# A change to a kernel

A Trainium2 kernel in raw Bass. Each change is traced through the code before it is run; then its result is given, and at the end why.

## The inputs

From the reference program:

~~~python
kernel_name = 'mk_audio_tower_d1_tok_aud1d512_r4_067c72'
~~~

The reference program's inputs, by name, type and shape:

~~~text
x: float32 [32, 40000]
L0_ffn_Wq: float32 [512, 128]
L0_ffn_bq: float32 [512]
L0_ffn_ln_g: float32 [64]
L0_ffn_ln_b: float32 [64]
L0_ffn_keys0: float32 [64, 32]
L0_ffn_keys1: float32 [64, 32]
L0_ffn_expert_down: float32 [4096, 128]
L0_ffn_expert_up: float32 [4096, 128]
~~~

## The kernel

This version passes the check below. Parts that the changes do not touch are left out, as marked.

~~~python
from contextlib import ExitStack
import numpy as np
import concourse.bass as bass
from concourse import mybir
F32 = mybir.dt.float32
BF16 = mybir.dt.bfloat16
I32 = mybir.dt.int32
U32 = mybir.dt.uint32
ALU = mybir.AluOpType
ACT = mybir.ActivationFunctionType
AX = mybir.AxisListType
D = 128
B, LEN = 32, 40000
NF = LEN // D + 1
TAIL = LEN - (NF - 1) * D
PAIRS = B // 2
PT = 2 * NF
NT = 5
START = [0, 128, 256, 384, PT - 128]
NTILES = PAIRS * NT
CH = [(0, 128), (128, 128), (256, NF - 256)]
H, QD, HALF, KEYS, TOP = 8, 64, 32, 64, 16
CAND = [(0, 1, 16, 0), (1, 1, 8, 16), (2, 2, 5, 24), (4, 4, 3, 34), (8, 8, 1, 46)]
NC = 54
NC8 = 38
FOLD = [(slice(34, 38), 0, 12), (slice(38, 42), 0, 8), (slice(42, 46), 0, 4), (slice(50, 54), 0, 4),
        (slice(46, 50), 1, 4), (slice(32, 34), 1, 12)]
NX, NY = 32, 4
NS = 4
NG, NQ = 4, 32
PICKED = -1000.0
SHIFT = 64.0
BASE = 768.0
RSQRT_MAGIC = float(0x5F3759DF)
RING = [0, 1, 0, 1, 2]
F_USES = [
# ... lines 37 to 39 left out
READ = {"VAR": ("stat_full", 1, 1), "ST0": ("stdT_full", 2, 1), "ST1": ("stdT_full", 2, 2)}
for _b in range(2):
    READ[f"xT{_b}"] = ("xT_copied", 2, _b + 1)
    READ[f"hc{_b}"] = ("hcs_full", 2, _b + 1)
    READ[f"xnT{_b}"] = ("xnT_copied", 2, _b + 1)
    READ[f"O{_b}"] = ("h2c_full", 2, _b + 1)
    READ[f"VT{_b}"] = ("vt_full", 2, _b + 1)
    READ[f"hT{_b}"] = ("hidTn_full", 2, _b + 1)
    for _c in range(3):
# ... lines 49 to 51 left out
def ring_use(k, t):
    return 2 * k + t // 2 if t < NT - 1 else k
def after(eng, sem, value):
    if isinstance(value, int) and value <= 0:
        return
    eng.wait_ge(sem, value)
def exists(k, t, lag):
    return not isinstance(k, int) or 0 <= NT * k + t - lag < NTILES
def build(nc, x, Wq, bq, ln_g, ln_b, keys0, keys1, down, up, ident_d, dct_d, indc_d, sel_d, row8_d, sel3_d, out):
    h2_dram = nc.dram_tensor("h2_scratch", [B * NF, D], F32).ap()
    out_rows = out.rearrange("b f d -> (b f) d")
    ctx = ExitStack()
    with ctx:
        def sb(name, shape, dt=F32):
            return ctx.enter_context(nc.sbuf_tensor(name, shape, dt))
        def pb(name, shape):
            return ctx.enter_context(nc.psum_tensor(name, shape, F32))
        def sem(name):
            return ctx.enter_context(nc.semaphore(name))
# ... lines 71 to 74 left out
        indc = sb("indc", [128, 5, 40])
        cneg64 = sb("cneg64", [128, 1])
        cpick = sb("cpick", [128, 1])
        cquart = sb("cquart", [128, 1])
        cdig = sb("cdig", [128, NS])
        c15 = sb("c15", [128, 86])
        WcT = sb("WcT", [128, 512])
        WK = sb("WK", [128, 1024])
        bKs = sb("bKs", [81, 1024], BF16)
        WB = indc[:, 4, 24:40]
# ... lines 85 to 97 left out
        KB = sb("KB", [128, 256])
        DT = sb("DT", [128, 128])
# ... lines 100 to 102 left out
        hcs = sb("hcs", [128, 2, 3, D + 1])
        xns = sb("xns", [128, 2, 3, D + 1])
        xnT = xT
        E = sb("E", [128, 2, 3, NF])
        h2c = sb("h2c", [128, 2, 3, D])
        h2n = sb("h2n", [128, 2, 3, D])
        hid = sb("hid", [128, 2, 3, D])
        hidTn = sb("hidTn", [128, PT])
        hidT = sb("hidT", [128, NT, 128])
        sq = sb("sq", [128, 4, PT])
        statT = sb("statT", [40, PT])
        rden = sb("rden", [128, 6])
        ss = [sb(f"ss{i}", [128, 6]) for i in (1, 2)]
        root_x, root_xh, root_y, root_a = (sb(f"root_{w}", [128, 86]) for w in ("x", "xh", "y", "a"))
        sv = [root_x[:, 80:86], sb("sv2", [128, 6])]
        sxh = [root_xh[:, 80:86], sb("sxh2", [128, 6])]
        sy = [root_y[:, 80:86], sb("sy2", [128, 6])]
        n2, rn = root_x[:, 0:80], root_y[:, 0:80]
        sa = sb("sa", [128, 40])
        v3 = sb("v3", [128, 40])
        xh3 = sb("xh3", [128, 40])
        y3 = sb("y3", [128, 40])
# ... lines 125 to 157 left out
        alpha = sb("alpha", [128, 3, 2, 128, NQ], BF16)
        WD = sb("WD", [128, 3, 3 * NY, NQ])
        ws = sb("ws", [128, NY, NQ])
        GL = sb("GL", [128, NY, NT, NQ])
        G = sb("G", [128, NY, NQ])
# ... lines 163 to 189 left out
        SC = pb("SC", [128, 1024])
        U = pb("U", [128, 512])
        EB = pb("EB", [128, 512])
        STE = EB[:, 0:256]
        QB = [pb(f"QB{i}", [128, 512]) for i in range(2)]
        FO = QB[1][:, 384:512]
        FB = [pb(f"FB{i}", [128, 512]) for i in range(2)]
        names = """loaded head_loaded xin_zeroed zeroed wqT_full bmean_full wmean_full wcT_full bqc_in_full gbq_full bm_half bqT_full kss_part
            kseed_full knewton kn_full kbT_full dT_full weights_ready x_full xT_copied ss1_full sv1 seed1_full
            newton1 xn_full xnT_copied e_full rden_full h2c_full ss2_full sv2 seed2_full newton2 h2_full
            hid_full hidTn_full sq_full v3_full seed3_full newton3 std_full stdT_full hidT_full
            inner_full gelu_full gl_full hcs_full scores_full sraw_full eb_full
            halves_full vs_full cs_full idxf_full ci_full c2_full zexp_full m_full wexp_full zs_full
# ... lines 203 to 211 left out
        def f_use(name):
            bank = 0 if name in F_USES[0] else 1
            return bank, F_USES[bank].index(name)
        def f_claim(eng, name, j):
            b, i = f_use(name)
            what, per, at = READ[F_USES[b][i - 1]]
            after(eng, s[what], per * (j if i else j - 1) + at)
            return FB[b]
        def f_wait(eng, name, j):
            b, i = f_use(name)
            eng.wait_ge(f_full[b], len(F_USES[b]) * j + i + 1)
            return FB[b]
# ... lines 224 to 233 left out
            def pair(k, fronts):
                for t in range(NT):
                    for p in range(4):
                        slot(k, t, p)
                        if fronts > 0:
                            front(k + 1, t, p)
                        if fronts > 1 and t == NT - 1 and p >= 2:
                            front(k + 2, -1, p)
# ... lines 242 to 277 left out
            def front(j, t, p):
                if (t, p) == (2, 0):
                    if not isinstance(j, int) or j + 1 < PAIRS:
                        load_x(j + 1)
                if (t, p) in ((2, 1), (2, 2)):
                    b = p - 1
                    row = (2 * j + b) * NF
                    sp.wait_ge(s["h2_full"], 2 * j + b + 1)
                    sp.dma_start(h2_dram[bass.ds(row, 256), :].rearrange("(c p) d -> p c d", c=2),
                                 h2n[:, b, 0:2, :]).then_inc(h2_stored[b], 16)
                    sp.dma_start(h2_dram[bass.ds(row + 256, NF - 256), :],
                                 h2n[0:NF - 256, b, 2, :]).then_inc(h2_stored[b], 16)
# ... lines 290 to 316 left out
            def transposes(name, j, src, rows_done):
                b = int(name[-1])
                bank = f_claim(pe, name, j)
                rows_done()
                for c, (st, n) in enumerate(CH):
                    last = nc.tensor.transpose(bank[:, st:st + n], src[0:n, b, c, 0:D], ident[0:n, 0:n])
                last.then_inc(f_full[f_use(name)[0]], 1)
# ... lines 324 to 392 left out
            def inner(k):
                pe.wait_ge(s["sraw_full"], NT * k + NT)
                for y in range(NY):
                    at = 160 * y if y < 3 else 512
                    for g in range(NG):
                        w = DT[:, y:128:NY]
                        last = mm(SC[32 * g:32 * g + 32, at:at + 160], w, hidT[:, :, NQ * g:NQ * g + NQ], start=True, stop=True)
                last.then_inc(s["inner_full"], 1)
            def scores(k1, t1):
                pe.wait_ge(s["hidT_full"], k1 + 1)
                pe.wait_ge(s["stdT_full"], 2 * k1 + 2)
                after(pe, s["sraw_full"], NT * k1 + t1)
                after(pe, s["gelu_full"], k1)
                for half in range(2):
                    cols = slice(512 * half, 512 * half + 512)
                    mm(SC[:, cols], hidT[:, t1, :], WK[:, cols], start=True, stop=False)
                    last = mm(SC[:, cols], stdT[:, t1, :], bKs[:, cols], start=False, stop=True)
                last.then_inc(s["scores_full"], 1)
            def rows(src, eye, dst, end):
                for a in range(2):
                    last = mm(dst[:, 128 * a:128 * a + 128], src[:, 16 * a:16 * a + 16, :].rearrange("p c h -> p (c h)"),
                              eye[:], start=(a == 0), stop=False, skip_group_check=True)
                for i, (cells, a, row) in enumerate(FOLD):
                    w = H * (cells.stop - cells.start)
                    last = mm(dst[8 * row:8 * row + w, 128 * a:128 * a + 128],
                              src[:, cells, :].rearrange("p c h -> p (c h)"), eye[:], start=False,
                              stop=(end and i == len(FOLD) - 1), skip_group_check=True)
                return last
            def less(buf, i):
                return mm(U[:, 0:256], minusb[:], wp[:, buf, i, :], start=False, stop=(i == 1), skip_group_check=True)
# ... lines 423 to 505 left out
        def _(act):
            A = nc.scalar.activation
            def setup():
                act.wait_ge(s["kbT_full"], 1)
                A(KB[:], SC[:, 0:256], ACT.Copy).then_inc(s["weights_ready"], 1)
                act.wait_ge(s["dT_full"], 1)
                A(DT[:], QB[0][:, 0:128], ACT.Copy).then_inc(s["weights_ready"], 1)
                act.wait_ge(s["bqT_full"], 1)
                A(bqc[:], QB[1][:, 0:4], ACT.Copy).then_inc(s["weights_ready"], 1)
                A(identb[:], ident[:], ACT.Copy).then_inc(s["identb_full"], 1)
                A(minusb[:], ident[:], ACT.Copy, scale=-1.0).then_inc(s["identb_full"], 1)
                act.wait_ge(s["weights_ready"], 5)
                act.wait_ge(s["zeroed"], 2)
                A(sel3b[:].rearrange("p j n -> p (j n)"), sel3[:], ACT.Copy).then_inc(s["identb_full"], 1)
            def squares(dst, src, over, b, done):
                for c, (st, n) in enumerate(CH):
                    last = A(over[0:n, b, c, 0:D], src(c, n), ACT.Square, accum_out=dst[0:n, 3 * b + c:3 * b + c + 1])
                last.then_inc(done, 1)
                return last
            def front(j, t, p):
                if (t, p) == (-1, 3):
                    if j == 0:
                        act.wait_ge(s["zeroed"], 2)
                    for b in range(2):
                        bank = f_wait(act, f"xT{b}", j)
                        A(xT[:, NF * b:NF * b + NF], bank[:, 0:NF], ACT.Copy).then_inc(s["xT_copied"], 1)
                if (t, p) == (0, 0):
                    for b in range(2):
                        bank = f_wait(act, f"hc{b}", j)
                        squares(ss[0], lambda c, n: bank[0:n, 129 * c:129 * c + D], xns, b, s["ss1_full"])
                        after(act, s["h2c_full"], 2 * j + b - 1)
                        A(hcs[:, b, 0:2, :], bank[:, 0:258].rearrange("p (c d) -> p c d", c=2), ACT.Copy)
                        n = CH[2][1]
                        A(hcs[0:n, b, 2, :], bank[0:n, 258:387], ACT.Copy).then_inc(s["hcs_full"], 1)
                if (t, p) == (0, 2):
                    act.wait_ge(s["newton1"], 12 * j + 12)
                    act.wait_ge(s["hcs_full"], 2 * j + 2)
                    for b in range(2):
                        for c, (st, n) in enumerate(CH):
                            last = A(xns[0:n, b, c, 0:D], hcs[0:n, b, c, 0:D], ACT.Copy,
                                     scale=sy[0][0:n, 3 * b + c:3 * b + c + 1])
                        last.then_inc(s["xn_full"], 1)
                if (t, p) == (0, 3):
                    for b in range(2):
                        bank = f_wait(act, f"xnT{b}", j)
                        A(xnT[:, NF * b:NF * b + NF], bank[:, 0:NF], ACT.Copy).then_inc(s["xnT_copied"], 1)
                if (t, p) in ((0, 3), (1, 0)):
                    b = t
                    after(act, s["gl_full"], j - 1)
                    for c, (st, n) in enumerate(CH):
                        name = f"S{b}{c}"
                        bank = f_wait(act, name, j)
                        A(E[0:n, b, c, :], bank[0:n, 0:NF], ACT.Exp, bias=cneg64[0:n, :]).then_inc(s["e_full"], 1)
                if (t, p) == (2, 0):
                    for b in range(2):
                        act.wait_ge(s["h2c_full"], 2 * j + b + 1)
                        squares(ss[1], lambda c, n: h2c[0:n, b, c, :], hid, b, s["ss2_full"])
                    for b in range(2):
                        after(act, h2_stored[b], 32 * j)
                        for c, (st, n) in enumerate(CH):
                            last = A(h2n[0:n, b, c, :], h2c[0:n, b, c, :], ACT.Identity, bias=hcs[0:n, b, c, D:D + 1])
                        last.then_inc(s["h2_full"], 1)
                if (t, p) == (2, 1):
                    act.wait_ge(s["newton2"], 12 * j + 12)
                    for b in range(2):
                        for c, (st, n) in enumerate(CH):
# ... lines 572 to 574 left out
                if (t, p) == (2, 2):
                    for b in range(2):
                        bank = f_wait(act, f"hT{b}", j)
                        A(hidTn[:, NF * b:NF * b + NF], bank[:, 0:NF], ACT.Copy).then_inc(s["hidTn_full"], 1)
                if (t, p) in ((2, 2), (3, 0)):
                    b = t - 2
                    for c in range(4):
                        bank = f_wait(act, f"P{b}{c}", j)
                        A(sq[:, c, NF * b:NF * b + NF], bank[:, 0:NF], ACT.Square, bias=bqc[:, c:c + 1]
                          ).then_inc(s["sq_full"], 1)
                if (t, p) in ((2, 3), (3, 1)):
                    b = t - 2
                    bank = f_wait(act, f"VT{b}", j)
                    after(act, s["stat_full"], j)
                    A(statT[:, NF * b:NF * b + NF], bank[0:40, 0:NF], ACT.Copy).then_inc(s["vt_full"], 1)
                if (t, p) == (4, 0):
                    act.wait_ge(s["hidTn_full"], 2 * j + 2)
                    A(hidT[:, 0:4, :].rearrange("p t c -> p (t c)"), hidTn[:, 0:512], ACT.Copy)
                    A(hidT[:, 4, :], hidTn[:, START[4]:PT], ACT.Copy).then_inc(s["hidT_full"], 1)
                if (t, p) == (4, 0):
                    bank = f_wait(act, "ST0", j)
                    A(stdT[:, 0:4, :], bank[0:81, :].rearrange("p (t c) -> p t c", t=4), ACT.Copy).then_inc(s["stdT_full"], 1)
                    bank = f_wait(act, "ST1", j)
                    A(stdT[:, 4, :], bank[0:81, 0:128], ACT.Copy).then_inc(s["stdT_full"], 1)
            def slot(k, t, p):
                n = NT * k + t
                if p == 0 and exists(k, t, 2):
# ... lines 602 to 605 left out
                    after(act, s["y_full"], n - 2)
                    A(m[:], c2[:], ACT.Relu, scale=-1.0, bias=cpick[:]).then_inc(s["m_full"], 1)
                    after(act, s["wz_full"], n - 2)
                    A(wexp[:], cs[:, buf, :, :], ACT.Exp).then_inc(s["wexp_full"], 1)
# ... lines 610 to 620 left out
                if p == 0 and exists(k, t, 1):
                    buf = RING[(t - 1) % NT]
                    act.wait_ge(s["halves_full"], n)
                    after(act, s["ci_full"], n - 1)
                    A(idxf[:], idx[:, buf, :, :], ACT.Identity, bias=cquart[:]).then_inc(s["idxf_full"], 1)
                if p == 0 and exists(k, t, 3):
                    act.wait_ge(s["eb_full"], n - 2)
# ... lines 628 to 635 left out
                if p == 3 and t == NT - 1 and exists(k, 0, 0):
                    act.wait_ge(s["gelu_full"], k + 1)
                    after(act, s["g_full"], NT * k)
                    A(GL[:].rearrange("p y t q -> p (y t q)"), GLn, ACT.Copy).then_inc(s["gl_full"], 1)
                if p == 1 and exists(k, t, -1):
                    buf = RING[(t + 1) % NT]
                    act.wait_ge(s["scores_full"], n + 2)
                    after(act, s["halves_full"], n)
                    A(sraw[:, buf, :], SC[:], ACT.Copy).then_inc(s["sraw_full"], 1)
                if p == 1 and exists(k, t, 3):
                    act.wait_ge(s["rest1_full"], n - 2)
                    A(wp[:, RING[(t - 3) % NT], 1, :], U[:, 0:256], ACT.Copy).then_inc(s["w2_full"], 1)
                if p == 2 and exists(k, t, 3):
                    act.wait_ge(s["rest2_full"], n - 2)
                    A(wp[:, RING[(t - 3) % NT], 2, :], U[:, 0:256], ACT.Copy).then_inc(s["w3_full"], 1)
                if exists(k, t, 4):
                    act.wait_ge(s["quads_full"], 4 * (n - 4) + p + 1)
                if p == 3 and exists(k, t, 5):
                    buf = RING[t]
                    act.wait_ge(s["fo_full"], n - 4)
                    act.wait_ge(out_stored[buf], 16 * ring_use(k - 1, t) + 16)
                    A(ofin[:, buf, :], FO, ACT.Copy).then_inc(s["fin_full"], 1)
                if exists(k, t, 4):
                    if p == 0:
# ... lines 660 to 680 left out
        def _(pool):
            tt = nc.gpsimd.tensor_tensor
            def newton(y, xh, a, c, sem_, base):
                i = 0
                for r in range(3):
                    for o, p0, p1, op in ((a, y, y, ALU.mult), (a, a, xh, ALU.mult), (a, a, c, ALU.add), (y, y, a, ALU.mult)):
                        if i:
                            pool.wait_ge(sem_, base + i)
                        tt(o, p0, p1, op).then_inc(sem_, 1)
                        i += 1
            def setup():
                nc.gpsimd.memset(xin[:], 0.0).then_inc(s["xin_zeroed"], 1)
                nc.gpsimd.memset(ss[0][:], 1.0)
                nc.gpsimd.memset(ss[1][:], 1.0)
                nc.gpsimd.memset(c15[:], 1.5)
                nc.gpsimd.memset(one[:], 1.0)
                nc.gpsimd.memset(kp[:], 0.0).then_inc(s["zeroed"], 1)
                nc.gpsimd.memset(xns[:], 1.0)
                nc.gpsimd.memset(stdin[:], 0.0)
                nc.gpsimd.memset(Gd[:], 0.0)
                nc.gpsimd.memset(cneg64[:], -SHIFT)
                nc.gpsimd.memset(cpick[:], PICKED + 1.0)
                for c in range(NS):
                    nc.gpsimd.memset(cdig[:, c:c + 1], BASE - float(NY * NX // NS * c))
                nc.gpsimd.memset(cquart[:], -0.75).then_inc(s["zeroed"], 1)
                pool.wait_ge(s["zeroed"], 2)
                nc.gpsimd.memset(stdin[:, :, 0, :, 8:9], 1.0)
            def late(t, p):
                if (t, p) == (0, 1):
                    pool.wait_ge(s["kseed_full"], 1)
                    newton(ky[:], kxh[:], ka[:], c15[0:64, 0:2], s["knewton"], 0)
            def front(j, t, p):
                if (t, p) == (0, 2) and j == 0:
                    pool.wait_ge(s["seed1_full"], 1)
                    newton(sy[0][:], sxh[0][:], sa[:, 0:6], c15[:, 0:6], s["newton1"], 0)
                if (t, p) == (2, 0):
                    pool.wait_ge(s["seed2_full"], j + 1)
                    newton(sy[1][:], sxh[1][:], sa[:, 0:6], c15[:, 0:6], s["newton2"], 12 * j)
                if (t, p) == (3, 3):
                    pool.wait_ge(s["seed3_full"], j + 1)
                    newton(y3[:], xh3[:], sa[:], c15[:, 0:40], s["newton3"], 12 * j)
                    pool.wait_ge(s["newton3"], 12 * j + 12)
                    tt(std[:], v3[:], y3[:], ALU.mult).then_inc(s["std_steps"], 1)
                    def parts(i):
                        return stdin[:, :, i, :, 0:H]
                    def thrice(a):
                        return a.rearrange("p (t h) -> p t h", t=NT).unsqueeze(2).to_broadcast([128, NT, 3, H])
                    by_tile = "p (t h) -> p t h"
                    pool.wait_ge(s["std_steps"], 5 * j + 1)
                    tt(parts(0), thrice(std[:]), thrice(one[:]), ALU.mult).then_inc(s["std_steps"], 1)
                    pool.wait_ge(s["std_steps"], 5 * j + 2)
                    tt(sdr[:].rearrange(by_tile, t=NT), std[:].rearrange(by_tile, t=NT), parts(0)[:, :, 0, :],
                       ALU.subtract).then_inc(s["std_steps"], 1)
                    pool.wait_ge(s["std_steps"], 5 * j + 3)
                    tt(parts(1), thrice(sdr[:]), thrice(one[:]), ALU.mult).then_inc(s["std_steps"], 1)
                    pool.wait_ge(s["std_steps"], 5 * j + 4)
                    tt(sdr[:].rearrange(by_tile, t=NT), sdr[:].rearrange(by_tile, t=NT), parts(1)[:, :, 0, :],
                       ALU.subtract).then_inc(s["std_steps"], 1)
                    pool.wait_ge(s["std_steps"], 5 * j + 5)
                    tt(parts(2), thrice(sdr[:]), thrice(one[:]), ALU.mult).then_inc(s["std_full"], 1)
            def half_norms(j):
                def halves(a):
                    return a.rearrange("p (n a) -> p n a", a=2)
                def both(a):
                    return a.unsqueeze(2).to_broadcast([128, 40, 2])
                tt(halves(nB[:]), halves(nB[:]), both(std[:]), ALU.mult).then_inc(s["nrm_steps"], 1)
                tt(halves(nC[:]), both(v3[:]), C2[:].unsqueeze(1).to_broadcast([128, 40, 2]), ALU.mult
                   ).then_inc(s["nrm_steps"], 1)
                pool.wait_ge(s["nrm_steps"], 4 * j + 2)
                tt(nw[:], nA[:], nC[:], ALU.add).then_inc(s["nrm_steps"], 1)
                pool.wait_ge(s["nrm_steps"], 4 * j + 3)
                tt(n2[:], nw[:], nB[:], ALU.add).then_inc(s["nrm_steps"], 1)
            def cells(dst, v, done):
                halves = v.rearrange("p (h a) r -> p h a r", a=2)
                for i0, ni, nj, off in CAND:
                    by = "p (j i) h -> p h i j" if i0 == 4 else "p (i j) h -> p h i j"
                    o = dst[:, off:off + ni * nj, :].rearrange(by, i=ni)
                    a0 = halves[:, :, 0, i0:i0 + ni].unsqueeze(3).to_broadcast([128, H, ni, nj])
                    a1 = halves[:, :, 1, 0:nj].unsqueeze(2).to_broadcast([128, H, ni, nj])
                    last = tt(o, a0, a1, ALU.add)
                last.then_inc(done, 1)
            def slot(k, t, p):
                n = NT * k + t
                if p == 0 and exists(k, t, 5):
                    pool.wait_ge(s["wd_full"], 4 * (n - 4))
                    wd = WD[:, RING[t], :, :]
                    tt(ws[:], wd[:, 0:NY, :], wd[:, NY:2 * NY, :], ALU.add).then_inc(s["ws_steps"], 1)
                    pool.wait_ge(s["ws_steps"], 2 * (n - 5) + 1)
                    tt(ws[:], ws[:], wd[:, 2 * NY:3 * NY, :], ALU.add).then_inc(s["ws_steps"], 1)
# ... lines 770 to 815 left out
        def _(dve):
            V = nc.vector
            def seed(x_, xh, y, done):
                V.tensor_scalar(xh, x_, -0.5, None, ALU.mult)
                V.tensor_scalar(y.bitcast(I32), x_.bitcast(I32), -0.5, RSQRT_MAGIC, ALU.mult, ALU.add).then_inc(done, 1)
            def heads(ap, n=QD):
                return ap.rearrange("p (h q) -> p h q", q=n)
            def setup():
                dve.wait_ge(s["loaded"], 16 * 17)
                dve.wait_ge(s["zeroed"], 1)
                V.tensor_tensor(ksq[:], kin[:], kin[:], ALU.mult).then_inc(s["kss_part"], 1)
                dve.wait_ge(s["kss_part"], 1)
                V.tensor_reduce(kss[:], ksq[:], AX.X, ALU.add).then_inc(s["kss_part"], 1)
                dve.wait_ge(s["kss_part"], 2)
                V.tensor_scalar(kss[:], kss[:], 1e-24, None, ALU.max).then_inc(s["kss_part"], 1)
                dve.wait_ge(s["kss_part"], 3)
                seed(kss[:], kxh[:], ky[:], s["kseed_full"])
                V.tensor_reduce(bmean[:], heads(bqB[:]), AX.X, ALU.add).then_inc(s["bmean_full"], 1)
                dve.wait_ge(s["bmean_full"], 1)
                V.tensor_scalar(bmean[:], bmean[:], 1.0 / QD, None, ALU.mult).then_inc(s["bmean_full"], 1)
                dve.wait_ge(s["bmean_full"], 2)
                V.tensor_tensor(heads(bqB[:]), heads(bqB[:]), bmean[:].unsqueeze(2).to_broadcast([128, H, QD]),
                                ALU.subtract).then_inc(s["bqc_in_full"], 1)
                dve.wait_ge(s["bqc_in_full"], 1)
                V.tensor_tensor(heads(gbq[:]), heads(bqB[:]), gB[:].unsqueeze(1).to_broadcast([128, H, QD]),
                                ALU.mult).then_inc(s["gbq_full"], 1)
                V.tensor_tensor(heads(bm1[:]), heads(sel[:]), bB[0:9, :].unsqueeze(1).to_broadcast([9, H, QD]),
                                ALU.mult)
                dve.wait_ge(s["gbq_full"], 1)
                V.tensor_tensor(Bm[:], row8[:], gbq[0:9, :], ALU.mult).then_inc(s["bm_half"], 1)
                dve.wait_ge(s["bm_half"], 1)
                V.tensor_tensor(Bm[:], Bm[:], bm1[:], ALU.add).then_inc(s["weights_ready"], 1)
                dve.wait_ge(s["wqT_full"], 1)
                V.tensor_reduce(wmean[:], heads(U[:]), AX.X, ALU.add).then_inc(s["wmean_full"], 1)
                dve.wait_ge(s["wmean_full"], 1)
                V.tensor_scalar(wmean[:], wmean[:], 1.0 / QD, None, ALU.mult).then_inc(s["wmean_full"], 1)
                dve.wait_ge(s["wmean_full"], 2)
                V.tensor_tensor(heads(WcT[:]), heads(U[:]), wmean[:].unsqueeze(2).to_broadcast([128, H, QD]),
                                ALU.subtract).then_inc(s["wcT_full"], 1)
                dve.wait_ge(s["wcT_full"], 1)
                V.tensor_tensor(heads(WgT[:]), heads(WcT[:]), gB[:].unsqueeze(1).to_broadcast([128, H, QD]),
                                ALU.mult).then_inc(s["weights_ready"], 1)
                dve.wait_ge(s["knewton"], 12)
                for i in range(4):
                    V.tensor_scalar(kp[:, i, 32 * i:32 * i + 32], kin[:, i % 2, :], ky[:, i % 2:i % 2 + 1], None,
                                    ALU.mult).then_inc(s["kn_full"], 1)
            def row_mean(i, j):
                dve.wait_ge((s["ss1_full"], s["ss2_full"])[i], 2 * j + 2)
                V.tensor_scalar(sv[i][:], ss[i][:], 1.0 / D, 1e-5, ALU.mult, ALU.add).then_inc((s["sv1"], s["sv2"])[i], 1)
            def row_seed(i, j, done):
                row_mean(i, j)
                dve.wait_ge((s["sv1"], s["sv2"])[i], j + 1)
                seed(sv[i][:], sxh[i][:], sy[i][:], done)
            def front(j, t, p):
                if (t, p) == (0, 1) and j == 0:
                    row_seed(0, j, s["seed1_full"])
                if (t, p) == (1, 3):
                    for b in range(2):
                        bank = f_wait(dve, f"O{b}", j)
                        dve.wait_ge(s["hcs_full"], 2 * j + b + 1)
                        V.reciprocal(rden[:, 3 * b:3 * b + 2], bank[:, 128:258:129])
                        n = CH[2][1]
                        V.reciprocal(rden[0:n, 3 * b + 2:3 * b + 3], bank[0:n, 386:387]).then_inc(s["rden_full"], 1)
                        dve.wait_ge(s["rden_full"], 2 * j + b + 1)
                        for c, (st, n) in enumerate(CH):
                            last = V.scalar_tensor_tensor(out=h2c[0:n, b, c, :], in0=bank[0:n, 129 * c:129 * c + D],
                                                          scalar=rden[0:n, 3 * b + c:3 * b + c + 1], in1=hcs[0:n, b, c, 0:D],
                                                          op0=ALU.mult, op1=ALU.add)
                        last.then_inc(s["h2c_full"], 1)
                if (t, p) == (2, 1):
                    row_seed(1, j, s["seed2_full"])
                if (t, p) == (3, 3):
                    bank = f_wait(dve, "VAR", j)
                    stat = bank[:, 0:40 * NT].rearrange("p (t n) -> p t n", t=NT)
                    V.tensor_scalar(v3[:].rearrange("p (t h) -> p t h", t=NT), stat[:, :, 0:H], 1e-5, None, ALU.add
                                    ).then_inc(s["v3_full"], 1)
                    V.tensor_copy(nA[:].rearrange("p (t n) -> p t n", t=NT), stat[:, :, 8:24])
                    V.tensor_tensor(nB[:].rearrange("p (t n) -> p t n", t=NT), stat[:, :, 24:40],
                                    Bc2[:].unsqueeze(1).to_broadcast([128, NT, 16]), ALU.add).then_inc(s["stat_full"], 1)
                    dve.wait_ge(s["v3_full"], j + 1)
                    seed(v3[:], xh3[:], y3[:], s["seed3_full"])
            def norms(j):
                dve.wait_ge(s["nrm_steps"], 4 * j + 4)
                dve.wait_ge(s["newton1"], 12 * j + 12)
                V.scalar_tensor_tensor(out=n2[:], in0=nw[:], scalar=1e-7, in1=n2[:], op0=ALU.mult, op1=ALU.max
                                       ).then_inc(s["n2_steps"], 1)
                dve.wait_ge(s["n2_steps"], 2 * j + 1)
                V.scalar_tensor_tensor(out=n2[:].rearrange("p (n a) -> p n a", a=2),
                                       in0=v3[:].unsqueeze(2).to_broadcast([128, 40, 2]), scalar=1e-24,
                                       in1=n2[:].rearrange("p (n a) -> p n a", a=2), op0=ALU.mult, op1=ALU.max
                                       ).then_inc(s["n2_steps"], 1)
                if j + 1 < PAIRS:
                    row_mean(0, j + 1)
                    dve.wait_ge(s["sv1"], j + 2)
                dve.wait_ge(s["n2_steps"], 2 * j + 2)
                after(dve, s["vs_full"], NT * j)
                after(dve, s["xn_full"], 2 * j + 2)
                seed(root_x[:], root_xh[:], root_y[:], s["seed4_full"])
            def digits(k, t):
                n = NT * k + t
                if exists(k, t, 3):
                    old = RING[(t - 3) % NT]
                    dve.wait_ge(s["his_full"], n - 2)
                    after(dve, s["beta_full"], n - 3)
                    V.scalar_tensor_tensor(out=lo[:], in0=STE, scalar=BASE, in1=hi[:, 0, :], op0=ALU.add, op1=ALU.subtract
                                           ).then_inc(s["lo_full"], 1)
                    after(dve, s["quads_full"], 4 * (n - 4))
                    h8 = hi[:].rearrange("p c (m q) -> p c m q", q=NQ)
                    a8 = alpha[:, old, :, :, :].rearrange("p a (g c x) q -> p c (a g) x q", g=NG, c=NS)
                    for xx in range(NX // NS):
                        last = V.tensor_scalar(a8[:, :, :, xx, :], h8, BASE + float(NY * xx), None, ALU.is_equal)
                    last.then_inc(s["alpha_full"], 1)
                    after(dve, s["bw_full"], n - 4)
                    dve.wait_ge(s["lo_full"], n - 2)
                    for y in range(NY):
                        last = V.tensor_scalar(beta[:, old, y, :], lo[:], y - 1.5, None, ALU.is_equal)
                    last.then_inc(s["beta_full"], 1)
            def slot(k, t, p):
# ... lines 934 to 938 left out
                if exists(k, t, 0) and p in (1, 2):
# ... lines 940 to 949 left out
                    else:
                        for i in range(16):
                            dve.wait_ge(chain, 16 + i + 1)
                            V.max(vals[:, buf, i, 8:16], rest[i]).then_inc(chain, 1)
                        for i in range(16):
                            V.max_index(idx[:, buf, i, 0:8], vals[:, buf, i, 0:8], raw[i]).then_inc(chain, 1)
                        if t == 0:
                            norms(k)
                        for i in range(16):
                            dve.wait_ge(chain, 32 + i + 1)
                            last = V.max_index(idx[:, buf, i, 8:16], vals[:, buf, i, 8:16], rest[i])
                            last.then_inc(chain if i < 15 else s["halves_full"], 1)
                if p == 2:
                    digits(k, t)
                if p == 1:
                    sums = exists(k, t, 2)
                    if sums:
                        dve.wait_ge(s["cand_chain"], 31)
                        dve.sem_clear(s["cand_chain"])
                        dve.wait_ge(s["zexp_full"], n - 1)
                        V.tensor_reduce(zs[:], zexp[:], AX.X, ALU.add).then_inc(s["zs_full"], 1)
                    if sums:
                        dve.wait_ge(s["zs_full"], n - 1)
                        after(dve, s["wz_full"], n - 2)
                        V.reciprocal(rz[:], zs[:]).then_inc(s["rz_full"], 1)
                if p == 3:
                    if exists(k, t, 1):
# ... lines 977 to 988 left out
                        for h in range(H):
                            dve.wait_ge(chain, 2 * H + h + 1)
                            V.match_replace(c2[:, :, h], top[:, h, 8:16], crest[:, h, :], PICKED
                                            ).then_inc(chain if h < H - 1 else s["c2_full"], 1)
                    if exists(k, t, 0):
                        dve.wait_ge(s["top_chain"], 79)
                        dve.sem_clear(s["top_chain"])
            def late(t, p):
                if (t, p) == (0, 1):
                    setup()
                if (t, p) == (2, 1):
                    step = s["wb_steps"]
                    V.tensor_tensor(heads(tmpb[:]), heads(WgT[:]), bB[:].unsqueeze(1).to_broadcast([128, H, QD]), ALU.mult
                                    ).then_inc(step, 1)
                    dve.wait_ge(step, 1)
                    V.tensor_reduce(WB, heads(tmpb[:], HALF), AX.X, ALU.add).then_inc(step, 1)
                    dve.wait_ge(step, 2)
                    V.tensor_scalar(WB, WB, 2.0, None, ALU.mult).then_inc(step, 1)
                    V.tensor_tensor(heads(tmpb[:]), heads(gbq[:]), bB[:].unsqueeze(1).to_broadcast([128, H, QD]), ALU.mult
                                    ).then_inc(step, 1)
                    dve.wait_ge(step, 4)
                    V.tensor_reduce(Bc2[:], heads(tmpb[:], HALF), AX.X, ALU.add).then_inc(step, 1)
                    dve.wait_ge(step, 5)
                    V.tensor_scalar(Bc2[:], Bc2[:], 2.0, None, ALU.mult)
                    V.tensor_tensor(bsq[:], bB[:], bB[:], ALU.mult).then_inc(step, 1)
                    dve.wait_ge(step, 6)
                    V.tensor_reduce(C2[:], heads(bsq[:], HALF), AX.X, ALU.add).then_inc(step, 1)
                    V.tensor_tensor(gsq[:], gcol[:], gcol[:], ALU.mult).then_inc(step, 1)
                    dve.wait_ge(step, 8)
# ... lines 1018 to 1034 left out
    tt = np.arange(D)[None, :].astype(np.float64)
    basis = np.cos(np.pi * (2.0 * tt + 1.0) * kk / (2.0 * D))
    scale = np.full((D, 1), np.sqrt(2.0 / D))
    scale[0, 0] = np.sqrt(1.0 / D)
# ... lines 1039 to 1057 left out
_INS = ["x", "L0_ffn_Wq", "L0_ffn_bq", "L0_ffn_ln_g", "L0_ffn_ln_b", "L0_ffn_keys0", "L0_ffn_keys1",
        "L0_ffn_expert_down", "L0_ffn_expert_up"]
def kernel(**inputs):
# ... lines 1061 to 1064 left out
    for name, a in [(n, inputs[n]) for n in _INS] + list(constants().items()):
        a = np.ascontiguousarray(a)
        arrays[f"in_{name}"] = a
        args.append(nc.dram_tensor(f"in_{name}", a.shape, mybir.dt.from_np(a.dtype), kind="ExternalInput").ap())
    out = nc.dram_tensor("out_0", (B, NF, D), F32, kind="ExternalOutput").ap()
# ... lines 1070 to 1073 left out
~~~

## The check

Each version is built for the chip and then run in the instruction-level simulator with its race detector on. The run must end, and the outputs must be finite and agree with the reference within bounds. A version can fail by a data race, a semaphore race, a deadlock, NaN or inf, wrong values, a read of memory that it has not written, or a refusal by the build. The simulator fills memory that was never written with NaN and refuses most reads of bytes that still belong to an earlier tile.

## Change 1, to the kernel above

~~~diff
--- before.py
+++ after.py
@@ -42,7 +42,7 @@
     READ[f"xT{_b}"] = ("xT_copied", 2, _b + 1)
     READ[f"hc{_b}"] = ("hcs_full", 2, _b + 1)
     READ[f"xnT{_b}"] = ("xnT_copied", 2, _b + 1)
-    READ[f"O{_b}"] = ("h2c_full", 2, _b + 1)
+    READ[f"O{_b}"] = ("osc_full", 2, _b + 1)
     READ[f"VT{_b}"] = ("vt_full", 2, _b + 1)
     READ[f"hT{_b}"] = ("hidTn_full", 2, _b + 1)
     for _c in range(3):
@@ -75,6 +75,7 @@
         indc = sb("indc", [128, 5, 40])
         cneg64 = sb("cneg64", [128, 1])
         cpick = sb("cpick", [128, 1])
+        cseed = sb("cseed", [128, 2])
         cquart = sb("cquart", [128, 1])
         cdig = sb("cdig", [128, NS])
         c15 = sb("c15", [128, 86])
@@ -105,6 +106,7 @@
         xnT = xT
         E = sb("E", [128, 2, 3, NF])
         h2c = sb("h2c", [128, 2, 3, D])
+        osc = sb("osc", [128, 2, 3, D])
         h2n = sb("h2n", [128, 2, 3, D])
         hid = sb("hid", [128, 2, 3, D])
         hidTn = sb("hidTn", [128, PT])
@@ -196,7 +198,7 @@
         FB = [pb(f"FB{i}", [128, 512]) for i in range(2)]
         names = """loaded head_loaded xin_zeroed zeroed wqT_full bmean_full wmean_full wcT_full bqc_in_full gbq_full bm_half bqT_full kss_part
             kseed_full knewton kn_full kbT_full dT_full weights_ready x_full xT_copied ss1_full sv1 seed1_full
-            newton1 xn_full xnT_copied e_full rden_full h2c_full ss2_full sv2 seed2_full newton2 h2_full
+            newton1 xn_full xnT_copied e_full rden_full osc_full h2c_full ss2_full sv2 seed2_full newton2 h2_full
             hid_full hidTn_full sq_full v3_full seed3_full newton3 std_full stdT_full hidT_full
             inner_full gelu_full gl_full hcs_full scores_full sraw_full eb_full
             halves_full vs_full cs_full idxf_full ci_full c2_full zexp_full m_full wexp_full zs_full
@@ -517,6 +519,12 @@
                 act.wait_ge(s["weights_ready"], 5)
                 act.wait_ge(s["zeroed"], 2)
                 A(sel3b[:].rearrange("p j n -> p (j n)"), sel3[:], ACT.Copy).then_inc(s["identb_full"], 1)
+            def guess(x_, xh, y, done):
+                A(xh, x_, ACT.Copy, scale=-0.5)
+                A(y.bitcast(I32), x_.bitcast(I32), ACT.Identity, scale=-0.5, bias=cseed[0:x_.shape[0], 0:1]).then_inc(done, 1)
+            def row_mean(i, j):
+                act.wait_ge(s["ss1_full"] if i == 0 else s["ss2_full"], 2 * j + 2)
+                A(sv[i][:], ss[i][:], ACT.Identity, scale=1.0 / D, bias=cseed[:, 1:2]).then_inc(s["sv1"] if i == 0 else s["sv2"], 1)
             def squares(dst, src, over, b, done):
                 for c, (st, n) in enumerate(CH):
                     last = A(over[0:n, b, c, 0:D], src(c, n), ACT.Square, accum_out=dst[0:n, 3 * b + c:3 * b + c + 1])
@@ -533,6 +541,13 @@
                     for b in range(2):
                         bank = f_wait(act, f"hc{b}", j)
                         squares(ss[0], lambda c, n: bank[0:n, 129 * c:129 * c + D], xns, b, s["ss1_full"])
+                    after(act, s["newton1"], 12 * j)
+                    row_mean(0, j)
+                    if isinstance(j, int) and j == 0:
+                        act.wait_ge(s["sv1"], 1)
+                        guess(sv[0][:], sxh[0][:], sy[0][:], s["seed1_full"])
+                    for b in range(2):
+                        bank = f_wait(act, f"hc{b}", j)
                         after(act, s["h2c_full"], 2 * j + b - 1)
                         A(hcs[:, b, 0:2, :], bank[:, 0:258].rearrange("p (c d) -> p c d", c=2), ACT.Copy)
                         n = CH[2][1]
@@ -556,10 +571,22 @@
                         name = f"S{b}{c}"
                         bank = f_wait(act, name, j)
                         A(E[0:n, b, c, :], bank[0:n, 0:NF], ACT.Exp, bias=cneg64[0:n, :]).then_inc(s["e_full"], 1)
+                if (t, p) == (1, 3):
+                    for b in range(2):
+                        bank = f_wait(act, f"O{b}", j)
+                        act.wait_ge(s["rden_full"], 2 * j + b + 1)
+                        after(act, s["h2_full"], 2 * j + b - 1)
+                        for c, (st, n) in enumerate(CH):
+                            last = A(osc[0:n, b, c, :], bank[0:n, 129 * c:129 * c + D], ACT.Copy,
+                                     scale=rden[0:n, 3 * b + c:3 * b + c + 1])
+                        last.then_inc(s["osc_full"], 1)
                 if (t, p) == (2, 0):
                     for b in range(2):
                         act.wait_ge(s["h2c_full"], 2 * j + b + 1)
                         squares(ss[1], lambda c, n: h2c[0:n, b, c, :], hid, b, s["ss2_full"])
+                    row_mean(1, j)
+                    act.wait_ge(s["sv2"], j + 1)
+                    guess(sv[1][:], sxh[1][:], sy[1][:], s["seed2_full"])
                     for b in range(2):
                         after(act, h2_stored[b], 32 * j)
                         for c, (st, n) in enumerate(CH):
@@ -587,6 +614,9 @@
                     bank = f_wait(act, f"VT{b}", j)
                     after(act, s["stat_full"], j)
                     A(statT[:, NF * b:NF * b + NF], bank[0:40, 0:NF], ACT.Copy).then_inc(s["vt_full"], 1)
+                if (t, p) == (3, 3):
+                    act.wait_ge(s["v3_full"], j + 1)
+                    guess(v3[:], xh3[:], y3[:], s["seed3_full"])
                 if (t, p) == (4, 0):
                     act.wait_ge(s["hidTn_full"], 2 * j + 2)
                     A(hidT[:, 0:4, :].rearrange("p t c -> p (t c)"), hidTn[:, 0:512], ACT.Copy)
@@ -645,6 +675,12 @@
                 if p == 1 and exists(k, t, 3):
                     act.wait_ge(s["rest1_full"], n - 2)
                     A(wp[:, RING[(t - 3) % NT], 1, :], U[:, 0:256], ACT.Copy).then_inc(s["w2_full"], 1)
+                if p == 2 and t == 0 and exists(k, 0, 0):
+                    if k + 1 < PAIRS:
+                        act.wait_ge(s["sv1"], k + 2)
+                    act.wait_ge(s["n2_steps"], 2 * k + 2)
+                    after(act, s["vs_full"], NT * k)
+                    guess(root_x[:], root_xh[:], root_y[:], s["seed4_full"])
                 if p == 2 and exists(k, t, 3):
                     act.wait_ge(s["rest2_full"], n - 2)
                     A(wp[:, RING[(t - 3) % NT], 2, :], U[:, 0:256], ACT.Copy).then_inc(s["w3_full"], 1)
@@ -700,6 +736,9 @@
                 nc.gpsimd.memset(Gd[:], 0.0)
                 nc.gpsimd.memset(cneg64[:], -SHIFT)
                 nc.gpsimd.memset(cpick[:], PICKED + 1.0)
+                nc.gpsimd.memset(cseed[:, 0:1], RSQRT_MAGIC)
+                nc.gpsimd.memset(cseed[:, 1:2], 1e-5)
+                nc.gpsimd.memset(root_x[:], 1.0)
                 for c in range(NS):
                     nc.gpsimd.memset(cdig[:, c:c + 1], BASE - float(NY * NX // NS * c))
                 nc.gpsimd.memset(cquart[:], -0.75).then_inc(s["zeroed"], 1)
@@ -713,6 +752,13 @@
                 if (t, p) == (0, 2) and j == 0:
                     pool.wait_ge(s["seed1_full"], 1)
                     newton(sy[0][:], sxh[0][:], sa[:, 0:6], c15[:, 0:6], s["newton1"], 0)
+                if (t, p) == (1, 3):
+                    for b in range(2):
+                        pool.wait_ge(s["osc_full"], 2 * j + b + 1)
+                        pool.wait_ge(s["hcs_full"], 2 * j + b + 1)
+                        tt(h2c[:, b, 0:2, :], osc[:, b, 0:2, :], hcs[:, b, 0:2, 0:D], ALU.add)
+                        n = CH[2][1]
+                        tt(h2c[0:n, b, 2, :], osc[0:n, b, 2, :], hcs[0:n, b, 2, 0:D], ALU.add).then_inc(s["h2c_full"], 1)
                 if (t, p) == (2, 0):
                     pool.wait_ge(s["seed2_full"], j + 1)
                     newton(sy[1][:], sxh[1][:], sa[:, 0:6], c15[:, 0:6], s["newton2"], 12 * j)
@@ -743,6 +789,7 @@
                     return a.rearrange("p (n a) -> p n a", a=2)
                 def both(a):
                     return a.unsqueeze(2).to_broadcast([128, 40, 2])
+                pool.wait_ge(s["stat_full"], j + 1)
                 tt(halves(nB[:]), halves(nB[:]), both(std[:]), ALU.mult).then_inc(s["nrm_steps"], 1)
                 tt(halves(nC[:]), both(v3[:]), C2[:].unsqueeze(1).to_broadcast([128, 40, 2]), ALU.mult
                    ).then_inc(s["nrm_steps"], 1)
@@ -859,31 +906,14 @@
                 for i in range(4):
                     V.tensor_scalar(kp[:, i, 32 * i:32 * i + 32], kin[:, i % 2, :], ky[:, i % 2:i % 2 + 1], None,
                                     ALU.mult).then_inc(s["kn_full"], 1)
-            def row_mean(i, j):
-                dve.wait_ge((s["ss1_full"], s["ss2_full"])[i], 2 * j + 2)
-                V.tensor_scalar(sv[i][:], ss[i][:], 1.0 / D, 1e-5, ALU.mult, ALU.add).then_inc((s["sv1"], s["sv2"])[i], 1)
-            def row_seed(i, j, done):
-                row_mean(i, j)
-                dve.wait_ge((s["sv1"], s["sv2"])[i], j + 1)
-                seed(sv[i][:], sxh[i][:], sy[i][:], done)
             def front(j, t, p):
-                if (t, p) == (0, 1) and j == 0:
-                    row_seed(0, j, s["seed1_full"])
                 if (t, p) == (1, 3):
                     for b in range(2):
                         bank = f_wait(dve, f"O{b}", j)
-                        dve.wait_ge(s["hcs_full"], 2 * j + b + 1)
+                        after(dve, s["h2c_full"], 2 * j + b - 1)
                         V.reciprocal(rden[:, 3 * b:3 * b + 2], bank[:, 128:258:129])
                         n = CH[2][1]
                         V.reciprocal(rden[0:n, 3 * b + 2:3 * b + 3], bank[0:n, 386:387]).then_inc(s["rden_full"], 1)
-                        dve.wait_ge(s["rden_full"], 2 * j + b + 1)
-                        for c, (st, n) in enumerate(CH):
-                            last = V.scalar_tensor_tensor(out=h2c[0:n, b, c, :], in0=bank[0:n, 129 * c:129 * c + D],
-                                                          scalar=rden[0:n, 3 * b + c:3 * b + c + 1], in1=hcs[0:n, b, c, 0:D],
-                                                          op0=ALU.mult, op1=ALU.add)
-                        last.then_inc(s["h2c_full"], 1)
-                if (t, p) == (2, 1):
-                    row_seed(1, j, s["seed2_full"])
                 if (t, p) == (3, 3):
                     bank = f_wait(dve, "VAR", j)
                     stat = bank[:, 0:40 * NT].rearrange("p (t n) -> p t n", t=NT)
@@ -892,8 +922,6 @@
                     V.tensor_copy(nA[:].rearrange("p (t n) -> p t n", t=NT), stat[:, :, 8:24])
                     V.tensor_tensor(nB[:].rearrange("p (t n) -> p t n", t=NT), stat[:, :, 24:40],
                                     Bc2[:].unsqueeze(1).to_broadcast([128, NT, 16]), ALU.add).then_inc(s["stat_full"], 1)
-                    dve.wait_ge(s["v3_full"], j + 1)
-                    seed(v3[:], xh3[:], y3[:], s["seed3_full"])
             def norms(j):
                 dve.wait_ge(s["nrm_steps"], 4 * j + 4)
                 dve.wait_ge(s["newton1"], 12 * j + 12)
@@ -904,13 +932,6 @@
                                        in0=v3[:].unsqueeze(2).to_broadcast([128, 40, 2]), scalar=1e-24,
                                        in1=n2[:].rearrange("p (n a) -> p n a", a=2), op0=ALU.mult, op1=ALU.max
                                        ).then_inc(s["n2_steps"], 1)
-                if j + 1 < PAIRS:
-                    row_mean(0, j + 1)
-                    dve.wait_ge(s["sv1"], j + 2)
-                dve.wait_ge(s["n2_steps"], 2 * j + 2)
-                after(dve, s["vs_full"], NT * j)
-                after(dve, s["xn_full"], 2 * j + 2)
-                seed(root_x[:], root_xh[:], root_y[:], s["seed4_full"])
             def digits(k, t):
                 n = NT * k + t
                 if exists(k, t, 3):
@@ -953,9 +974,9 @@
                             V.max(vals[:, buf, i, 8:16], rest[i]).then_inc(chain, 1)
                         for i in range(16):
                             V.max_index(idx[:, buf, i, 0:8], vals[:, buf, i, 0:8], raw[i]).then_inc(chain, 1)
-                        if t == 0:
-                            norms(k)
                         for i in range(16):
+                            if t == 0 and i == 8:
+                                norms(k)
                             dve.wait_ge(chain, 32 + i + 1)
                             last = V.max_index(idx[:, buf, i, 8:16], vals[:, buf, i, 8:16], rest[i])
                             last.then_inc(chain if i < 15 else s["halves_full"], 1)
~~~

### Trace

1. The diff, hunk by hunk.
- `READ["O{b}"]`: the bank is now released by `osc_full`.
- New `cseed [128,2]`, `osc [128,2,3,D]` and semaphore `osc_full`.
- ACT gains `guess` and `row_mean`.
- ACT front (0,0): `row_mean(0, j)` into `sv[0]` = `root_x[:, 80:86]`, with a seed for j = 0; the `hcs` copies move to a second loop.
- ACT (1,3): O bank times `rden` into `osc`.
- ACT (2,0): `row_mean(1)`, seed of `sxh[1]`, `sy[1]`.
- ACT (3,3): seed of `xh3`, `y3`.
- ACT slot (0,2): seed of `root_xh`, `root_y`.
- Pool setup: memsets of `cseed` and `root_x`.
- Pool (1,3): `h2c = osc + hcs`, increments `h2c_full`.
- Pool `half_norms`: waits on `stat_full`.
- DVE loses `row_mean`, `row_seed`, the `h2c` product and the seeds; the reciprocals wait on `h2c_full`; `norms(k)` moves to i = 8.

2. Left out: `drive`, the PE front, the ACT body of (2,1), and the pool code that runs the 86-wide Newton and calls `half_norms`.

3. Legality and first writes. Pool operands `osc`, `hcs` and `h2c` are in SBUF; the product's PSUM read is now on ACT. `cseed` is written before the second `zeroed` increment, and ACT waits `zeroed` ≥ 2 at (-1,3) for j = 0, before any use. `osc` adds 3072 bytes per partition; the total cannot be formed. ACT writes `osc[0:n, b, c]` with n = 128, 128, 57, and pool reads exactly those rows. On whether an ACT Identity takes int32 in and out, the Trainium skill does not say; it stays an open build risk.

4. The O bank. DVE reads it in the reciprocals; ACT waits `rden_full` ≥ 2j+b+1 before reading it, so the two PSUM reads are serial. `osc_full` gains one per b, matching `("osc_full", 2, _b + 1)`. Since `osc_full` follows `rden_full`, it releases both readers. If O0 and O1 share a bank, PE's O1 claim waits `osc_full`; ACT's b = 0 needs only `rden_full` 2j+1, so no cycle forms.

5. Reuse of `rden` and `osc`. DVE at j = 1, b = 0 waits `h2c_full` ≥ 1, which pool raises after `osc_full` ≥ 1, after ACT read `rden[:, 0:3]`. At j = 15, b = 1 it waits 30, pair 14's b = 1. ACT rewrites `osc` after `h2_full` ≥ 2j+b−1; those `h2n` writes followed `h2c_full` of the same pair and b, hence pool's read. Closed.

6. Pool's write of `h2c`. The printed readers are ACT's squares and `h2n` of pair j−1. The ACT wait on `h2_full` precedes `osc_full`, which pool waits for. `hcs` is read after `hcs_full` ≥ 2j+b+1 and rewritten after `h2c_full` ≥ 2j+b−1, now raised by pool's read. The chain holds.

7. `sv[0]`, first write. The memset of `root_x` precedes `zeroed` 2. For j = 0, `row_mean` waits `ss1_full` ≥ 2, and the seed waits `sv1` ≥ 1.

8. `sv[0]`, later writes against the previous reader. From `pair`, slot(k,0,p) is followed by front(k+1,0,p). ACT order: front(k+1,0,0) writes `sv[0]` of pair k+1; slot(k,0,2) seeds from `root_x`; pool's Newton gives `newton1` = 12(k+1)+12; front(k+1,0,2) waits for it. For j = 1 the wait `newton1` ≥ 12 covers the j = 0 seed. For j = 2 it waits 24, the Newton after slot(0,0,2)'s seed. For j = 15 it waits 180. All were already awaited at front(j−1,0,2), so no hang. Does pool read `root_x`? Columns 0:80 are `n2`, and 80:86 are read only by the seed. Closed.

9. Seed 4, reads. `sv1` counts 1 after j = 0, 2 after j = 1; k = 0 waits 2, k = 14 waits 16, k = 15 skips and reads pair 15's value, written long before. `n2_steps` ≥ 2k+2 comes from `norms(k)` on DVE at (k,0,2). `norms` needs `nrm_steps` 4k+4 and `newton1` 12k+12, both from earlier work. The chain waits at i ≥ 8 are unaffected by the move, as `norms` does not increment `chain`.

10. Seed 4, writes. The wait `after(dve, s["xn_full"], 2*j+2)` is gone. It ordered the write of `root_y[:, 80:86]` = `sy[0]` after ACT's scale reads at front(k,0,2). Both now sit on ACT. Is completion still proven? `xn_full` of pair k precedes PE's xnT, then S, O, `rden_full`, `h2c_full`, which ACT waited on at front(k,2,0). Proven through the chain. `vs_full` ≥ 5k is kept for the readers of `rn`. Does a later writer of `n2` overtake the seed's read? `half_norms(k+1)` follows the Newton on pool that waited for `seed4_full`, in left-out lines.

11. `squares` at (0,0) now run for both b before any `hcs` copy. If hc0 and hc1 share one bank, ACT's `f_wait hc1` needs PE's hc1, whose claim waits `READ["hc0"]` = `hcs_full` ≥ 2j+1, raised only in the second loop: a deadlock. `F_USES` is left out, so the bank assignment cannot be read. Two banks and names ending in 0 and 1 permit one bank each; the printed lines show no more. A repeated `f_wait` on the same value passes at once.

12. Seed 2. `row_mean(1, j)` waits `ss2_full` 2j+2, the seed waits `sv2` j+1. `sv[1]` is rewritten after pair j−1's seed read it; ACT waited `newton2` ≥ 12j at (2,1) of pair j−1, which also covers pool's use of `sxh[1]` and `sy[1]`. ACT's own scale reads of `sy[1]` at (2,1) lead to `hid_full`, PE's hT, and ACT's `f_wait hT` at (2,2). Closed. Pool waits `seed2_full` at (2,0), after its (1,3) adds; ACT raises it at (2,0), needing only `h2c_full`.

13. `ss[0]` and `ss[1]` rewrites. `squares` of pair j+1 overwrite `ss[0]` read by `row_mean(0, j)`; ACT waits `sv1` ≥ k+2 = j+1 at slot(j−1,0,2), before then. For j = 0 the explicit wait serves. `ss[1]` is covered by `sv2` j+1.

14. Seed 3. ACT waits `v3_full` j+1. Are pool's uses of `xh3`, `y3` from pair j−1 finished? They precede `std_full`, PE's ST banks, and ACT's `f_wait ST0` at (4,0). The seed reads `v3`; DVE rewrites it at pair j+1 after `norms(j)`, which waited `nrm_steps`, downstream of `seed3_full`. Formerly `seed3_full` followed the `nA`/`nB` writes on DVE; the new `stat_full` ≥ j+1 wait replaces that order. ACT only touches SBUF here, so no VAR bank conflict.

15. In `guess`, only the second instruction increments. The Trainium skill page "PSUM — Partial Sum Buffer" states ScalarE's queue is strict FIFO and that attached increments fire on completion; the two outputs are disjoint. The DVE's later `n2` write does not overlap `sv[0]`.

16. Weighing. No unordered access is certain in the printed lines. The ranked risks: the hc0/hc1 bank question of step 11, the int32 activation of step 3, then a race in left-out lines. The riskiest new access is the `root_y` write, closed by `act.wait_ge(s["h2c_full"], 2*j+b+1)` and `vs_full`. The forecast is a pass.

Verdict before the run: it passes the check (chance of passing: 66 in 100).

### Result

The version failed with a data race.

~~~text
RaceCondition: Single-core race (core 0)
READ(alpha) without proper synchronization with prior op WRITE(alpha) which is DVE instruction #16, but this READ is only synchronized with DVE instructions through #15.
Prior Instruction I-23355 : DVE TensorTensor wait:S[wcT_full]>=1 out=[dt.float32@alpha_set+6976:[[12288, 128], [1, 512]]] in=[dt.float32@WcT_set:[[512, 128], [1, 512]], dt.float32@alpha_set+8000:[[12288, 128], [0, 8], [1, 64]]] op=AluOpType.mult  update:S[weights_ready]++1
Current Instruction I-23367 : DVE TensorTensor out=[dt.float32@alpha_set+5120:[[12288, 128], [1, 512]]] in=[dt.float32@alpha_set+6976:[[12288, 128], [1, 512]], dt.float32@alpha_set+8064:[[12288, 128], [0, 8], [1, 64]]] op=AluOpType.mult  update:S[wb_steps]++1
~~~

## Trying a fix

The message concerns two DVE TensorTensors. The prior one, DVE instruction #16, is `setup`'s product into `WgT` (alpha_set+6976), which increments `weights_ready`. The current one is the first product of `late(2, 1)`, which reads `WgT` and increments `wb_steps`. DVE's last proof about its own queue reaches #15, the `WcT` write behind `wcT_full`; no printed DVE wait counts #16. Before the change, the deleted `row_seed(1, j, ...)` in `front` at (2, 1) waited for `ss2_full` from ACT. ACT's `setup` waits for `weights_ready` 5, so that wait likely carried the proof; where `setup` is called is left out. Deleting the row seed removed it, and the kept O-bank waits evidently do not replace it. A repair must prove #16 complete before this read. A wait at the reader names the true dependency and leaves the seeds on ACT.

~~~diff
--- before.py
+++ after.py
@@ -1020,4 +1020,5 @@
                 if (t, p) == (2, 1):
                     step = s["wb_steps"]
+                    dve.wait_ge(s["weights_ready"], 5)
                     V.tensor_tensor(heads(tmpb[:]), heads(WgT[:]), bB[:].unsqueeze(1).to_broadcast([128, H, QD]), ALU.mult
                                     ).then_inc(step, 1)
~~~

Five printed increments feed `weights_ready`: three ACT copies and DVE's `Bm` and `WgT`, so 5 includes #16. A hang is unlikely: ACT's first use of `bqc` is at (2, 2), so its `setup` likely runs earlier, and the only DVE work behind its own waits is from (0, 1). No space is added. Left-out overlays of `alpha` may have leaned on the deleted `ss2_full` wait too, and the hc0/hc1 bank order and int32 seeds remain unproven, so a second fault may show. Chance of passing: 70 in 100.

The patched version passed the check.

The run confirms that this read was the only fault the check still met; not run on a chip. The patch cures it and gives up none of the change. Level 5 also counts three ACT copies and `Bm`, so DVE may wait for ACT; `kn_full`, raised by DVE alone after `WgT`, would order less. "Deleting the row seed removed it" is too narrow: the deleted `rden_full` wait also counted DVE's later work. The place of ACT's `setup` was guessed.

## Why change 1 failed

The message supplies the rule: program order alone does not order a DVE read after DVE's own earlier write. Both lines stand in the passing kernel. There DVE waited on its own later instructions in between: `dve.wait_ge(s["rden_full"], 2 * j + b + 1)` at (1,3), and likely the `sv1` or `sv2` wait of `row_seed`; the order of `late` and `front` is left out. The change removed these. The new `after(dve, s["h2c_full"], 2 * j + b - 1)` gets −1 and 0 at j = 0 and emits nothing.

The Trainium skill page "VectorE: DVE Perf Modes" reports that one intervening DVE op removes the stale same-engine read. The four `kp` writes intervene, so the page is laxer than the message and likely only the checker objects (not run on a chip).

The trace in hindsight. No step visited DVE `setup` or `late`, both printed as far as the read at fault. Step 1 recorded "DVE loses `row_mean`, `row_seed`, the `h2c` product and the seeds", but step 10 alone named waits that left DVE (`xn_full`, `vs_full`); no step listed the others (`ss1_full`, `ss2_full`, `sv1`, `sv2`, `hcs_full`, `rden_full`, `v3_full`, `n2_steps`) or asked which unchanged DVE reads leaned on them. Step 5 ran the new `h2c_full` wait for j = 1 and j = 15 only. After the `WgT` write, `setup` waits only on `knewton`, which stems from `kseed_full` (#5). Step 16's "No unordered access is certain in the printed lines" was therefore unfounded.

The counts in steps 3, 5, 8 and 9 hold. The first two of the three risks that step 16 ranked, the hc0/hc1 deadlock (step 11) and the int32 activation (step 3), stand unchanged in the patched version, so neither fails this check. The third, a race in left-out lines, looked in the wrong place: the write and the read that race are both printed, and the forecast of a pass was wrong.

To carry over. When work moves off an engine, list every wait that leaves that engine's stream, above all waits on its own semaphores, and recheck unchanged later reads of buffers that the engine wrote in setup. Run replacement waits at j = 0, where a helper such as `after` may emit nothing.
